# A change to a kernel

A Trainium2 kernel in raw Bass. Each change is traced through the code before it is run; then its result is given, and at the end why.

## The inputs

From the reference program:

~~~python
kernel_name = 'mk_macaron_d1_jaxref_r8_0ead74'
~~~

The reference program's inputs, by name, type and shape:

~~~text
L0_attn_x: float32 [32, 256, 128]
L0_attn_W_in: float32 [772, 128]
L0_attn_conv_w: float32 [512, 4]
L0_attn_conv_b: float32 [512]
L0_attn_dt_bias: float32 [4]
L0_attn_A_log: float32 [4]
L0_attn_Dskip: float32 [4]
L0_attn_norm_w: float32 [256]
L0_attn_W_out: float32 [128, 256]
L0_attn_ln_g: float32 [128]
L0_attn_ln_b: float32 [128]
L0_ffn_Wr: float32 [128, 8]
L0_ffn_br: float32 [8]
L0_ffn_W1: float32 [8, 128, 256]
L0_ffn_b1: float32 [8, 256]
L0_ffn_W2: float32 [8, 256, 128]
L0_ffn_b2: float32 [8, 128]
~~~

## The kernel

This version passes the check below. Parts that the changes do not touch are left out, as marked.

~~~python
from contextlib import ExitStack
import concourse.bass as bass
from concourse import mybir
ALU = mybir.AluOpType
ACT = mybir.ActivationFunctionType
AX = mybir.AxisListType
F32 = mybir.dt.float32
BF16 = mybir.dt.bfloat16
I32 = mybir.dt.int32
ENGINE = mybir.EngineType
P = 128
D = 128
D_INNER = 256
NHEADS = 4
HEADDIM = D_INNER // NHEADS
NSTATE = 128
D_CONV = 4
NEXP = 8
FF = 256
EPS = 1e-5
SEQ = 256
CH = SEQ // P
BW = 4
TW = BW * CH
ROWS_BOUND = (2 * TW * P + NEXP * (P - 1)) // P
GROUP = 4
IN_FLIGHT = 3
RING = GROUP * IN_FLIGHT
NB = -(-ROWS_BOUND // RING) * RING
GROUPS = NB // GROUP
ROUNDS = NB // RING
ZCOL, XCOL, DTCOL = 0, D_INNER, 2 * D_INNER + 2 * NSTATE
NPROJ = DTCOL + NHEADS
MAGIC = 0x5F3759DF
HUGE = 3.0e38
class Chain:
    def __init__(self, eng, sem, base):
        self.eng, self.sem, self.base, self.k = eng, sem, base, 0
# ... lines 39 to 41 left out
    def settle(self):
        self.eng.wait_ge(self.sem, self.base + self.k)
    def link(self, ins):
        self.mark(ins)
        yield
        self.settle()
def advance(side, pieces=1):
    for _ in range(pieces):
        next(side, None)
def finish(side):
    for _ in side:
        pass
RSQRT_STEPS = 12
DISPATCH_STEPS = 2 * TW + 1 + RSQRT_STEPS + 30
MIX0_STEPS = 3 * TW + 2 * RSQRT_STEPS + 17
SCAN_STEPS = 2 * BW + 1 + RSQRT_STEPS
COMBINE_STEPS = TW
def build_program(nc, x, w_in_t, conv_w, conv_b, dt_bias, a_log, dskip, norm_w, w_out_t,
                  ln_g, ln_b, wr, br, w1, b1, w2, b2, out):
    n_seq = x.shape[0]
    NT = n_seq * SEQ // P
    NW = NT // TW
# ... lines 64 to 66 left out
    sorted_in = [nc.dram_tensor(f"sorted_in{p}", [NB * P, D], F32, kind="Internal").ap() for p in range(2)]
    sorted_out = [nc.dram_tensor(f"sorted_out{p}", [NB * P, D], F32, kind="Internal").ap() for p in range(2)]
    cs_dram = nc.dram_tensor("cs_rows", [CH * BW * NHEADS, P], F32, kind="Internal").ap()
    with ExitStack() as ctx:
        def sb(name, shape, dt=F32):
            return ctx.enter_context(nc.sbuf_tensor(name, shape, dt))
        def sem(name):
            return ctx.enter_context(nc.semaphore(name))
        ident = sb("ident", [P, P])
        upper = sb("upper", [P, P])
        below_bf = sb("below_bf", [P, P], BF16)
        ones = sb("ones", [P, P])
        ones_bf = sb("ones_bf", [P, P], BF16)
        causal = sb("causal", [P, 3, P])
# ... lines 81 to 86 left out
        w_out_sb = sb("w_out_sb", [P, 2, D])
        conv_w_sb = sb("conv_w_sb", [P, 4, D_CONV])
        conv_b_sb = sb("conv_b_sb", [P, 4])
        dtb_sb = sb("dtb_sb", [P, NHEADS])
# ... lines 91 to 100 left out
        X = sb("X", [P, NT, D])
# ... lines 102 to 152 left out
        cs_t = sb("cs_t", [P, CH * BW * NHEADS])
        ncs_t = sb("ncs_t", [P, CH, BW, NHEADS])
        cs_r = sb("cs_r", [CH * BW * NHEADS, P])
        csb = sb("csb", [P, CH, BW * NHEADS, P])
        acc = sb("acc", [P, 2, 2 * SEQ])
        xbc = sb("xbc", [P, 4, BW * SEQ])
        zs = sb("zs", [P, 2, BW * SEQ])
        xdt = sb("xdt", [P, 2, CH, NHEADS, HEADDIM])
        gm = sb("gm", [P, 2, 3, P])
        decay = sb("decay", [P, 2, 3 * NHEADS * P])
        yz = sb("yz", [P, 2, 2, SEQ])
        sq = sb("sq", [P, 2, SEQ])
        ss = sb("ss", [P, 2, SEQ])
        o_sb = sb("o_sb", [P, BW, 2 * D + 2 * 64])
        bank = [ctx.enter_context(nc.psum_tensor(f"bank{i}", [P, 512], F32)) for i in range(8)]
        def per_pass(name):
            return [sem(f"{name}_pass{p}") for p in range(2)]
        def per_group(name):
            return [[sem(f"{name}_pass{p}_group{s}") for s in range(IN_FLIGHT)] for p in range(2)]
        weights_loaded = sem("weights_loaded")
        pool_consts = sem("pool_consts")
        pool_fill = sem("pool_fill")
        sorted_zeroed = sem("sorted_zeroed")
        fixed_dve = sem("fixed_dve")
# ... lines 177 to 227 left out
        p_zs = sem("p_zs")
        b_chain = sem("b_chain")
        b_T = sem("b_T")
        b_G = sem("b_G")
        b_xdt = sem("b_xdt")
        b_gm = sem("b_gm")
        b_decay = sem("b_decay")
        b_mix = sem("b_mix")
        b_Y = sem("b_Y")
        b_yz = sem("b_yz")
        b_sq = sem("b_sq")
        b_ss = sem("b_ss")
        b_O = sem("b_O")
        b_o = sem("b_o")
        b_x = sem("b_x")
        WEIGHT_DMAS = 17
        POOL_CONSTS = 10
        def consts_ready(eng):
            eng.wait_ge(weights_loaded, 16 * WEIGHT_DMAS)
            eng.wait_ge(pool_consts, POOL_CONSTS)
            eng.wait_ge(fixed_dve, 3)
            eng.wait_ge(fixed_act, 1)
        def step_past(eng, marker):
            eng.sem_inc(marker, 1)
# ... lines 252 to 254 left out
        def decay_view(s):
            first = s[:, 0:NHEADS * SEQ].rearrange("p (h l) -> p h l", h=NHEADS)
            second = s[:, NHEADS * SEQ:].rearrange("p (h l) -> p h l", h=NHEADS)
            return first, second
        FIRST, LOOP_FROM, LOOP_TO, LAST = -2, 2, NW - 2, NW + 1
        def has(v):
            return not isinstance(v, int) or 0 <= v < NW
        def count(v):
            return min(max(v, 0), NW) if isinstance(v, int) else v
        def wait_past(eng, semaphore, value):
            if not isinstance(value, int) or value > 0:
                eng.wait_ge(semaphore, value)
        def run_steps(eng, step):
            for k in range(FIRST, LOOP_FROM):
                step(k)
            with eng.Fori(LOOP_FROM, LOOP_TO) as k:
                step(k)
            for k in range(LOOP_TO, LAST + 1):
                step(k)
        block = ctx.enter_context(nc.Block())
        @block.sync
        def _(sp):
# ... lines 277 to 326 left out
            def experts(v, p, next_v):
                wait_sp(gathered[p], 256 * v)
                coming = experts_of(p, IN_FLIGHT)
                for g in range(GROUPS):
                    ahead = g + IN_FLIGHT
                    if ahead == GROUPS and next_v is not None:
                        sources_ready(next_v, 1 - p)
                        coming = experts_of(1 - p, 0)
                    store(v, p, g)
                    if ahead < GROUPS:
                        load(p, ahead, coming)
                        if ahead + 1 < GROUPS:
                            coming = experts_of(p, ahead + 1)
                    elif next_v is not None:
                        load(1 - p, ahead - GROUPS, coming)
                        if ahead + 1 < GROUPS + IN_FLIGHT:
                            coming = experts_of(1 - p, ahead + 1 - GROUPS)
            def step(k):
                if has(k + 1):
                    if not has(k - 2):
                        first_loads(k + 1, 0)
                    experts(k + 1, 0, None)
                if has(k - 2):
                    wait_sp(c_x[1], TW * (k - 1))
                    sp.dma_start(out_rows[:, bass.ds((k - 2) * TW, TW), :],
                                 X[:, bass.ds((k - 2) * TW, TW), :]).then_inc(out_stored, 16)
                if has(k + 3) and not (isinstance(k, int) and k < 0):
                    load_x(k + 3)
                if has(k - 1):
                    first_loads(k - 1, 1)
                    experts(k - 1, 1, k + 2 if has(k + 2) else None)
            for k in range(FIRST, LOOP_FROM):
                step(k)
# ... lines 360 to 365 left out
        def _(pool):
            pool.memset(wr_pad[:], 0.0).then_inc(pool_fill, 1)
            pool.memset(yg[:], 0.0).then_inc(pool_fill, 1)
            pool.memset(ident[:], 0.0).then_inc(pool_consts, 1)
            pool.memset(ones[:], 1.0).then_inc(pool_consts, 1)
            pool.memset(ones_bf[:], 1.0).then_inc(pool_consts, 1)
            pool.memset(causal[:, 1, :], 1.0).then_inc(pool_consts, 1)
            pool.wait_ge(pool_consts, 4)
            pool.affine_select(out=ident[:], in_=ident[:], compare_op=ALU.not_equal, fill=1.0, base=0,
                               pattern=[[-1, P]], channel_multiplier=1).then_inc(pool_consts, 1)
            for dst in (upper[:], causal[:, 0, :], causal[:, 2, :]):
                pool.affine_select(out=dst, in_=ones[:], compare_op=ALU.is_ge, fill=0.0, base=0,
                                   pattern=[[1, P]], channel_multiplier=-1).then_inc(pool_consts, 1)
            pool.affine_select(out=below_bf[:], in_=ones_bf[:], compare_op=ALU.is_ge, fill=0.0, base=-1,
                               pattern=[[1, P]], channel_multiplier=-1).then_inc(pool_consts, 1)
            def numbers(dst, parts, base, pattern, n):
                if n:
                    pool.wait_ge(pool_fill, 2 + 2 * n)
                pool.iota(itmp[0:parts, 0:dst.free_size()], pattern=pattern, base=base,
                          channel_multiplier=0).then_inc(pool_fill, 1)
                pool.wait_ge(pool_fill, 3 + 2 * n)
                pool.tensor_copy(dst, itmp[0:parts, 0:dst.free_size()]).then_inc(pool_fill, 1)
            numbers(expert_rev[:].rearrange("p i e -> p (i e)"), P, NEXP, [[0, TW], [-1, NEXP]], 0)
            numbers(tile_start[:].rearrange("p e j -> p (e j)"), P, 0, [[0, NEXP], [P, TW]], 1)
            numbers(block_no[:].rearrange("p k e -> p (k e)"), 1, 0, [[1, NB], [0, NEXP]], 2)
            pool.memset(not_first[:], 1.0).then_inc(pool_fill, 1)
            pool.wait_ge(pool_fill, 9)
            pool.memset(not_first[:, :, 0:1], 0.0).then_inc(pool_consts, 1)
            pool.wait_ge(sorted_zeroed, 16 * 2 * -(-NB // (2 * TW)))
            def scatter(v, p):
                pool.wait_ge(d_plan[p], v + 1)
                wait_past(pool, e_T[p], v * NB)
                step_past(pool, pool_past)
                for k in range(2):
                    for i in range(TW):
                        pool.indirect_dma_start(
                            out=sorted_in[p], out_offset=bass.IndirectOffsetOnAxis(ap=idx[:, p, k, i:i + 1], axis=0),
                            in_=xn[:, p, i, :], in_offset=None).then_inc(scattered[p], 16)
            def gather(v, p, other):
                for s in range(IN_FLIGHT):
                    pool.wait_ge(y_stored[p][s], 16 * ROUNDS * (v + 1))
                wait_past(pool, c_x[p], TW * v)
                wait_past(pool, c_x[1 - p], TW * count(other))
                step_past(pool, pool_past)
                for k in range(2):
                    for i in range(TW):
                        pool.indirect_dma_start(
                            out=yg[:, k, i, :], out_offset=None, in_=sorted_out[p],
                            in_offset=bass.IndirectOffsetOnAxis(ap=idx[:, p, k, i:i + 1], axis=0)).then_inc(gathered[p], 16)
            def step(k):
                if has(k - 2):
                    gather(k - 2, 1, k + 1)
                if has(k + 1):
                    gather(k + 1, 0, k - 1)
                if has(k - 1):
                    scatter(k - 1, 1)
                if has(k + 2):
                    scatter(k + 2, 0)
            run_steps(pool, step)
        @block.scalar
        def _(act):
            act.wait_ge(weights_loaded, 16 * WEIGHT_DMAS)
            act.activation(aneg_sb[:], aneg_sb[:], ACT.Exp).then_inc(fixed_act, 1)
            consts_ready(act)
            def route(v, p):
                for half in range(2):
                    act.wait_ge(d_T[p], 2 * v + half + 1)
                    act.activation(xnT[:, 512 * half:512 * half + 512], bank[6][:], ACT.Copy).then_inc(d_xT[p], 1)
                    yield
                act.wait_ge(d_margin[p], v + 1)
                act.activation(ex[:], dm[:], ACT.Exp).then_inc(d_exp[p], 1)
            def prepare(v):
                for half in range(2):
                    act.wait_ge(m_T, 2 * v + half + 1)
                    act.activation(unT[:, 512 * half:512 * half + 512], bank[6][:], ACT.Identity,
                                   bias=lnb_sb[:], scale=lng_sb[:]).then_inc(m_uT, 1)
                    yield
                act.wait_ge(m_abs, v + 1)
                act.activation(dte[:], dta[:], ACT.Exp, scale=-1.0).then_inc(m_exp, 1)
                yield
                act.wait_ge(m_one, v + 1)
                act.activation(dtl[:], dtu[:], ACT.Ln).then_inc(m_log, 1)
                yield
                act.wait_ge(m_csT, v + 1)
                wait_past(act, cs_loaded, 16 * v)
                act.activation(cs_r[:], bank[7][0:CH * BW * NHEADS, 0:P], ACT.Copy).then_inc(m_csr, 1)
                act.wait_ge(m_csr, v + 1)
                act.dma_start(cs_dram, cs_r[:]).then_inc(cs_stored, 16)
                yield
                act.wait_ge(cs_stored, 16 * (v + 1))
                act.dma_start(csb[:].rearrange("p c k l -> p (c k l)"),
                              cs_dram.rearrange("r l -> (r l)").partition_broadcast(P)).then_inc(cs_loaded, 16)
            def experts(v, p, done, side, at):
                for q in range(2):
                    wait_past(act, e_Y[q], NB * done[q])
                def take_x(b):
                    act.wait_ge(e_T[p], v * NB + b + 1)
                    if b >= 2:
                        act.wait_ge(e_H[p], v * NB + b - 1)
                    act.activation(xbT[:, b % 2, :], bank[b % 2][:, 0:P], ACT.Copy).then_inc(e_xT[p], 1)
                def hidden(b):
                    act.wait_ge(e_H[p], v * NB + b + 1)
                    if b >= 2:
                        act.wait_ge(e_Y[p], v * NB + b - 1)
                    for f in range(2):
                        ins = act.activation(hb[:, b % 2, f, :], bank[2 + b % 2][:, P * f:P * f + P], ACT.Relu,
                                             bias=w1b[:, b % RING, FF + f:FF + f + 1])
                    ins.then_inc(e_h[p], 1)
                take_x(0)
                for b in range(NB):
                    if b + 1 < NB:
                        take_x(b + 1)
                    hidden(b)
                    advance(side, at.count(b))
                finish(side)
            def project(w):
                def silu(k):
# ... lines 483 to 485 left out
                for q in range(2):
                    for i in range(4):
# ... lines 488 to 491 left out
                        act.activation(acc[:, k % 2, :], bank[k % 4][:], ACT.Identity, bias=conv_b_sb[:, i:i + 1],
                                       scale=conv_w_sb[:, i, D_CONV - 1:D_CONV]).then_inc(p_acc, 1)
                        if k >= 1:
                            silu(k - 1)
# ... lines 496 to 500 left out
            def mixer(w, side):
                def decays(j):
                    if j == 0:
                        act.wait_ge(cs_loaded, 16 * (w + 1))
                    wait_past(act, b_Y, BW * w + j - 1)
                    first, second = decay_view(decay[:, j % 2, :])
                    for h in range(NHEADS):
                        act.activation(first[:, h, :].rearrange("p (c l) -> p c l", c=CH),
                                       csb[:, :, j * NHEADS + h, :], ACT.Exp,
                                       bias=ncs_t[:, 0, j, h:h + 1]).then_inc(b_decay, 1)
                    for h in range(NHEADS):
                        act.activation(second[:, h, :], csb[:, 1, j * NHEADS + h, :], ACT.Exp,
                                       bias=ncs_t[:, 1, j, h:h + 1]).then_inc(b_decay, 1)
                def square(j):
                    act.wait_ge(b_yz, BW * w + j + 1)
                    wait_past(act, b_ss, BW * w + j)
                    act.activation(sq[:], yz[:, j % 2], ACT.Square).then_inc(b_sq, 1)
                def take_out(j):
                    act.wait_ge(b_O, BW * w + j + 1)
                    act.activation(o_sb[:, j, :], bank[4 + j % 2][:, 0:2 * D + 2 * 64], ACT.Copy).then_inc(b_o, 1)
                project(w)
                advance(side)
                decays(0)
                advance(side)
                wait_past(act, b_x, TW * w)
                for j in range(BW):
                    if j + 1 < BW:
                        decays(j + 1)
                    square(j)
                    if j >= 1:
                        take_out(j - 1)
                    if j == 1:
                        advance(side)
                take_out(BW - 1)
                finish(side)
            def step(k):
                side = route(k - 1, 1) if has(k - 1) else iter(())
                if has(k + 1):
                    experts(k + 1, 0, (count(k + 1), count(k - 1)), side, ROUTE_AT)
                finish(side)
                side = route(k + 2, 0) if has(k + 2) else iter(())
                if has(k):
                    mixer(k, side)
                finish(side)
                side = prepare(k + 1) if has(k + 1) else iter(())
                if has(k - 1):
                    experts(k - 1, 1, (count(k + 2), count(k - 1)), side, PREPARE_AT)
                finish(side)
            ROUTE_AT = (8, 9, 15)
            PREPARE_AT = (14, 16, 17, 18, 22)
            run_steps(act, step)
        @block.tensor
        def _(pe):
            consts_ready(pe)
            def small_banks_free(plans0, plans1, prepared):
                wait_past(pe, d_plan[0], count(plans0))
                wait_past(pe, d_plan[1], count(plans1))
                wait_past(pe, m_chain, count(prepared) * MIX0_STEPS)
                wait_past(pe, m_csr, count(prepared))
            def route(v, p, used):
                small_banks_free(*used)
                for half in range(2):
                    if half == 1:
                        pe.wait_ge(d_xT[p], 2 * v + 1)
                    pe.wait_ge(d_xn[p], TW * v + 4 * half + 4)
                    for i in range(4):
                        mm = pe.transpose(bank[6][:, P * i:P * i + P], xn[:, p, 4 * half + i, :], ident[:])
                    mm.then_inc(d_T[p], 1)
                    yield
                for half in range(2):
                    pe.wait_ge(d_xT[p], 2 * v + half + 1)
                    for i in range(4 * half, 4 * half + 4):
                        mm = pe.matmul(bank[7][:, 64 * i:64 * i + 64], xnT[:, P * i:P * i + P], wr_pad[:],
                                       start=True, stop=True)
                mm.then_inc(d_logits[p], 1)
                yield
                pe.wait_ge(d_chosen[p], v + 1)
                by_expert = chosen[:].rearrange("p i e -> p e i")
                pe.matmul(bank[6][:, 0:64], below_bf[:], by_expert, start=True, stop=True)
                pe.matmul(bank[6][:, 64:128], ones_bf[:], by_expert, start=True, stop=True).then_inc(d_rank[p], 1)
            def prepare(v, used):
                small_banks_free(*used)
                for half in range(2):
                    pe.wait_ge(m_u, TW * v + 4 * half + 4)
                    if half == 1:
                        pe.wait_ge(m_uT, 2 * v + 1)
                    for i in range(4):
                        mm = pe.transpose(bank[6][:, P * i:P * i + P], un[:, 4 * half + i, :], ident[:])
                    mm.then_inc(m_T, 1)
                    yield
                pe.wait_ge(m_uT, 2 * v + 2)
                for i in range(TW):
                    mm = pe.matmul(bank[7][:, 64 * i:64 * i + 64], unT[:, P * i:P * i + P],
                                   w_in_sb[:, NPROJ - 64:NPROJ], start=True, stop=True)
                mm.then_inc(m_dt, 1)
                yield
                pe.wait_ge(m_a, v + 1)
                half = BW * NHEADS
                a_rows = a_t[:].rearrange("p c j h -> p (c j h)")
                pe.matmul(bank[6][:, 0:2 * half], upper[:], a_rows, start=True, stop=False)
                pe.matmul(bank[6][:, half:2 * half], ones[:], a_rows[:, 0:half], start=False,
                          stop=True).then_inc(m_cs, 1)
                yield
                pe.wait_ge(m_cst, v + 1)
                pe.transpose(bank[7][0:2 * half, 0:P], cs_t[:], ident[:]).then_inc(m_csT, 1)
# ... lines 606 to 609 left out
            def experts(v, p, done, side, at):
                banks_free(done)
                pe.wait_ge(d_plan[p], v + 1)
                def turn_x(b):
                    if b % GROUP == 0:
                        pe.wait_ge(xb_loaded[p][b % RING // GROUP], 16 * (ROUNDS * v + b // RING + 1))
                    if b >= 2:
                        pe.wait_ge(e_xT[p], v * NB + b - 1)
                    pe.transpose(bank[b % 2][:, 0:P], xb[:, b % RING, :], ident[:]).then_inc(e_T[p], 1)
                def up(b):
                    if b % GROUP == 0:
                        pe.wait_ge(w1_loaded[p][b % RING // GROUP], 16 * GROUP * (ROUNDS * v + b // RING + 1))
                    pe.wait_ge(e_xT[p], v * NB + b + 1)
                    if b >= 2:
                        pe.wait_ge(e_h[p], v * NB + b - 1)
                    for f in range(2):
                        mm = pe.matmul(bank[2 + b % 2][:, P * f:P * f + P], w1b[:, b % RING, P * f:P * f + P],
                                       xbT[:, b % 2, :], start=True, stop=True)
                        if f == 0:
                            numbers[b % 2] = expert_of(ENGINE.PE, p, b)
                    mm.then_inc(e_H[p], 1)
                def down(b):
                    e = numbers[b % 2]
                    pe.wait_ge(e_h[p], v * NB + b + 1)
                    if b >= 2:
                        pe.wait_ge(e_y[p], v * NB + b - 1)
                    for f in range(2):
                        mm = pe.matmul(bank[4 + b % 2][:, 0:P], hb[:, b % 2, f, :],
                                       w2_sb[:, bass.ds(2 * e + f, 1), :].rearrange("p a d -> p (a d)"),
                                       start=(f == 0), stop=(f == 1))
                    mm.then_inc(e_Y[p], 1)
                numbers = [None, None]
                turn_x(0)
                turn_x(1)
                up(0)
                for b in range(NB):
                    if b + 2 < NB:
                        turn_x(b + 2)
                    if b >= 1:
                        down(b - 1)
                    if b + 1 < NB:
                        up(b + 1)
                    advance(side, at.count(b))
                down(NB - 1)
                finish(side)
            def mixer(w, done, side):
                banks_free(done)
                for q in range(2):
                    for i in range(4):
# ... lines 659 to 661 left out
                        pe.matmul(bank[k % 4][:], w_in_sb[:, XCOL + P * i:XCOL + P * i + P],
                                  unT[:, 512 * q:512 * q + 512], start=True, stop=True).then_inc(p_xbc, 1)
                    for m in range(2):
                        if q == 1:
                            pe.wait_ge(p_zs, 4 * w + m + 1)
                        pe.matmul(bank[4 + m][:], w_in_sb[:, ZCOL + P * m:ZCOL + P * m + P],
                                  unT[:, 512 * q:512 * q + 512], start=True, stop=True).then_inc(p_z, 1)
                def sources(j):
                    wait_past(pe, b_xdt, BW * w + j)
                    for c in range(CH):
                        for m in range(2):
                            t = SEQ * j + P * c
                            mm = pe.transpose(bank[0][:, 256 * c + P * m:256 * c + P * m + P],
                                              xbc[:, m, t:t + P], ident[:])
                    mm.then_inc(b_T, 1)
                    wait_past(pe, b_gm, BW * w + j)
                    t = SEQ * j
                    pe.matmul(bank[1][:, 0:SEQ], xbc[:, 2, t:t + P], xbc[:, 3, t:t + SEQ], start=True, stop=True)
                    pe.matmul(bank[1][:, SEQ:SEQ + P], xbc[:, 2, t + P:t + SEQ], xbc[:, 3, t + P:t + SEQ],
                              start=True, stop=True).then_inc(b_G, 1)
                def outputs(j):
                    pe.wait_ge(b_mix, 2 * (BW * w + j + 1))
                    wait_past(pe, b_yz, BW * w + j - 1)
                    first, second = decay_view(decay[:, j % 2, :])
                    for h in range(NHEADS):
                        a = HEADDIM * (h % 2)
                        o = bank[2 + j % 2][a:a + HEADDIM, SEQ * (h // 2):SEQ * (h // 2) + SEQ]
                        pe.matmul(o, xdt[:, j % 2, 0, h, :], first[:, h, :], start=True, stop=False)
                        mm = pe.matmul(o[:, P:SEQ], xdt[:, j % 2, 1, h, :], second[:, h, :], start=False, stop=True)
                    mm.then_inc(b_Y, 1)
                def project_out(j):
                    pe.wait_ge(b_ss, BW * w + j + 1)
                    wait_past(pe, b_o, BW * w + j - 1)
                    o = bank[4 + j % 2]
                    for c in range(CH):
                        for m in range(2):
                            pe.matmul(o[:, D * c:D * c + D], yz[:, j % 2, m, P * c:P * c + P], w_out_sb[:, m, :],
                                      start=(m == 0), stop=(m == 1))
                        mm = pe.matmul(o[:, 2 * D + 64 * c:2 * D + 64 * c + 64], ss[:, j % 2, P * c:P * c + P],
                                       ones[:, 0:64], start=True, stop=True)
                    mm.then_inc(b_O, 1)
                advance(side)
                pe.wait_ge(p_silu, 8 * (w + 1))
                pe.wait_ge(p_tap, 8 * (w + 1))
                sources(0)
                advance(side)
                sources(1)
                advance(side)
                outputs(0)
                for j in range(BW):
                    if j + 2 < BW:
                        sources(j + 2)
                    if j + 1 < BW:
                        outputs(j + 1)
                    project_out(j)
                    if j == 1:
                        advance(side)
                finish(side)
            def step(k):
                side = route(k - 1, 1, (k + 2, k - 1, k + 1)) if has(k - 1) else iter(())
                if has(k + 1):
                    experts(k + 1, 0, (count(k + 1), count(k - 1), count(k)), side, ROUTE_AT)
                finish(side)
                side = route(k + 2, 0, (k + 2, k, k + 1)) if has(k + 2) else iter(())
                if has(k):
                    mixer(k, (count(k + 2), count(k - 1), count(k)), side)
                finish(side)
                side = prepare(k + 1, (k + 3, k, k + 1)) if has(k + 1) else iter(())
                if has(k - 1):
                    experts(k - 1, 1, (count(k + 2), count(k - 1), count(k + 1)), side, PREPARE_AT)
                finish(side)
            ROUTE_AT = (8, 9, 10, 15)
            PREPARE_AT = (14, 16, 17, 20, 22)
            run_steps(pe, step)
        @block.vector
        def _(dve):
            dve.wait_ge(weights_loaded, 16 * WEIGHT_DMAS)
            dve.wait_ge(fixed_act, 1)
            dve.tensor_scalar(aneg_sb[:], aneg_sb[:], -1.0, None, ALU.mult).then_inc(fixed_dve, 1)
            for m in range(2):
                dve.tensor_scalar(w_out_sb[:, m, :], w_out_sb[:, m, :], normw_sb[:, m:m + 1], None,
                                  ALU.mult).then_inc(fixed_dve, 1)
            consts_ready(dve)
            def rsqrt(ch, bufs):
# ... lines 746 to 760 left out
                    ch.mark(dve.bn_stats(stats[:, i, :], x_tile(v, i)))
                    yield
                ch.settle()
                step_past(dve, dve_past)
                for i in range(TW):
                    ch.mark(dve.bn_aggr(mv[:, i, :], stats[:, i, :]))
                    yield
                ch.settle()
                yield from ch.link(dve.tensor_scalar(rs_v[:], mv[:, :, 1], EPS, None, ALU.add))
            def over_experts(a):
                return a.unsqueeze(2).broadcast_to([P, TW, NEXP])
            def route(v, p, between):
                if p == 0:
                    dve.wait_ge(x_loaded, 16 * (v + 1))
                    step_past(dve, dve_past)
                ch = Chain(dve, d_chain[p], v * DISPATCH_STEPS)
                yield from moments(ch, v)
                yield from rsqrt(ch, rs)
                y = rs_y[:].bitcast(F32)
                wait_past(dve, scattered[p], 256 * v)
                for i in range(TW):
                    dve.tensor_scalar(xn[:, p, i, :], x_tile(v, i), mv[:, i, 0:1], y[:, i:i + 1],
                                      ALU.subtract, ALU.mult).then_inc(d_xn[p], 1)
                    yield
                dve.wait_ge(d_logits[p], v + 1)
                logits = bank[7][:].rearrange("p (i e) -> p i e", i=TW)[:, :, 0:NEXP]
                yield from ch.link(dve.tensor_tensor(lg[:], logits, br_sb[:].unsqueeze(1).broadcast_to([P, TW, NEXP]),
                                                     ALU.add))
                src = lg
                for k in range(2):
                    yield from ch.link(dve.tensor_reduce(mx[:, 2 * k, :], src[:], AX.X, ALU.max))
                    yield from ch.link(dve.tensor_tensor(sc[:], src[:], over_experts(mx[:, 2 * k, :]), ALU.is_equal))
                    yield from ch.link(dve.tensor_tensor(sc[:], sc[:], expert_rev[:], ALU.mult))
                    yield from ch.link(dve.tensor_reduce(mx[:, 2 * k + 1, :], sc[:], AX.X, ALU.max))
                    yield from ch.link(dve.tensor_tensor(oh[:, k], expert_rev[:], over_experts(mx[:, 2 * k + 1, :]),
                                                         ALU.is_equal))
                    if k == 0:
                        yield from ch.link(dve.scalar_tensor_tensor(lg2[:], oh[:, 0], -HUGE, lg[:], ALU.mult, ALU.add))
                        src = lg2
                dve.tensor_tensor(chosen[:], oh[:, 0], oh[:, 1], ALU.add).then_inc(d_chosen[p], 1)
                dve.tensor_tensor(dm[:], mx[:, 2, :], mx[:, 0, :], ALU.subtract).then_inc(d_margin[p], 1)
                yield
                yield from between
                dve.wait_ge(d_exp[p], v + 1)
                yield from ch.link(dve.tensor_scalar(rs_t[:], ex[:], 2.0, 2.0, ALU.mult, ALU.add))
                yield from ch.link(dve.reciprocal(gate[:, p, 0, :], rs_t[:]))
                ch.mark(dve.tensor_tensor(gate[:, p, 1, :], gate[:, p, 0, :], ex[:], ALU.mult))
                yield
                dve.wait_ge(d_rank[p], v + 1)
                before = bank[6][:, 0:64].rearrange("p (e i) -> p e i", e=NEXP)
                total = bank[6][:, 64:128].rearrange("p (e i) -> p e i", e=NEXP)
                yield from ch.link(dve.tensor_tensor_scan(incl[:].rearrange("p e i -> p (e i)"),
                                                          not_first[:].rearrange("p e i -> p (e i)"),
                                                          bank[6][:, 64:128], 0.0, ALU.mult, ALU.add))
# ... lines 815 to 818 left out
                yield from ch.link(dve.tensor_reduce(nblk[:], cmp[:], AX.X, ALU.add))
                yield from ch.link(dve.tensor_tensor_scan(bend[:], ones[:, 0:NEXP], nblk[:], 0.0, ALU.mult, ALU.add))
                yield from ch.link(dve.tensor_tensor(bstart[:], bend[:], nblk[:], ALU.subtract))
                yield from ch.link(dve.scalar_tensor_tensor(rank[:], bstart[:].unsqueeze(2).broadcast_to([P, NEXP, TW]),
# ... lines 823 to 835 left out
                step_past(dve, dve_past)
            def combine(v, p):
                ch = Chain(dve, c_chain[p], v * COMBINE_STEPS)
                dve.wait_ge(gathered[p], 256 * (v + 1))
                for i in range(TW):
                    ch.mark(dve.scalar_tensor_tensor(x_tile(v, i), yg[:, 0, i, :], gate[:, p, 0, i:i + 1],
                                                     x_tile(v, i), ALU.mult, ALU.add))
                    yield
                ch.settle()
                for i in range(TW):
                    dve.scalar_tensor_tensor(x_tile(v, i), yg[:, 1, i, :], gate[:, p, 1, i:i + 1],
                                             x_tile(v, i), ALU.mult, ALU.add).then_inc(c_x[p], 1)
                    yield
                dve.wait_ge(c_x[p], TW * (v + 1))
                step_past(dve, dve_past)
                assert ch.k == COMBINE_STEPS
            def prepare(v):
                ch = Chain(dve, m_chain, v * MIX0_STEPS)
                step_past(dve, dve_past)
# ... lines 855 to 905 left out
            def experts(v, p, done, side, rate):
                def rows(b):
                    e = numbers[b % 2]
                    dve.wait_ge(e_Y[p], v * NB + b + 1)
                    s = b % RING
                    if b % GROUP == 0 and b >= RING:
                        dve.wait_ge(y_stored[p][s // GROUP], 16 * (ROUNDS * v + b // RING))
                    elif b % GROUP == 0:
                        for q in range(2):
                            wait_past(dve, y_stored[q][s // GROUP], 16 * ROUNDS * done[q])
                    dve.tensor_tensor(yb[:, s, :].unsqueeze(1), bank[4 + b % 2][:, 0:P].unsqueeze(1),
                                      b2_sb[:, bass.ds(e, 1), :], ALU.add).then_inc(e_y[p], 1)
                dve.wait_ge(d_plan[p], v + 1)
                step_past(dve, dve_past)
                numbers = [expert_of(ENGINE.DVE, p, 0), None]
                for b in range(NB):
                    rows(b)
                    if b + 1 < NB:
                        numbers[(b + 1) % 2] = expert_of(ENGINE.DVE, p, b + 1)
                    advance(side, rate[b])
                finish(side)
            def mixer(w, side):
                for q in range(2):
                    for i in range(4):
                        k = 4 * q + i
                        dve.wait_ge(p_acc, 8 * w + k + 1)
                        a = acc[:, k % 2, :].rearrange("p (j t) -> p j t", j=2)
                        v = bank[k % 4][:].rearrange("p (j t) -> p j t", j=2)
                        for back in range(1, D_CONV):
                            if back > 1:
                                dve.wait_ge(p_older, 16 * w + 2 * k + back - 1)
                            ins = dve.scalar_tensor_tensor(
                                a[:, :, back:], v[:, :, :SEQ - back], conv_w_sb[:, i, D_CONV - 1 - back:D_CONV - back],
                                a[:, :, back:], ALU.mult, ALU.add)
                            ins.then_inc(p_older if back < D_CONV - 1 else p_tap, 1)
                            if k > 0:
                                advance(side, 2 if back < D_CONV - 1 else 1)
                def weights(j):
                    dve.wait_ge(b_T, BW * w + j + 1)
                    wait_past(dve, b_Y, BW * w + j - 1)
                    dve.tensor_tensor(xdt[:, j % 2], bank[0][:].rearrange("p (c h d) -> p c h d", c=CH, h=NHEADS),
                                      dt_t[:, :, j, :].unsqueeze(3).broadcast_to([P, CH, NHEADS, HEADDIM]),
                                      ALU.mult).then_inc(b_xdt, 1)
                    dve.wait_ge(b_G, BW * w + j + 1)
                    dve.tensor_tensor(gm[:, j % 2].rearrange("p a l -> p (a l)"), bank[1][:, 0:3 * P],
                                      causal[:].rearrange("p a l -> p (a l)"), ALU.mult).then_inc(b_gm, 1)
                    advance(side, 2)
                    dve.wait_ge(b_gm, BW * w + j + 1)
                    dve.wait_ge(b_decay, 8 * (BW * w + j + 1))
                    mixing = decay_view(decay[:, j % 2, :])
                    g = gm[:, j % 2].rearrange("p a l -> p (a l)")
                    for part, cols in ((0, slice(0, SEQ)), (1, slice(SEQ, 3 * P))):
                        n = cols.stop - cols.start
                        dve.scalar_tensor_tensor(mixing[part], mixing[part], 1.0,
                                                 g[:, cols].unsqueeze(1).broadcast_to([P, NHEADS, n]),
                                                 ALU.min, ALU.mult).then_inc(b_mix, 1)
                    advance(side, 4 if j >= 2 else 0)
                def gated(j):
                    dve.wait_ge(b_Y, BW * w + j + 1)
                    wait_past(dve, b_O, BW * w + j - 1)
                    for m in range(2):
                        t = slice(SEQ * j, SEQ * j + SEQ)
                        ch.mark(dve.scalar_tensor_tensor(yz[:, j % 2, m, :], xbc[:, m, t], dskip_sb[:, m:m + 1],
                                                         bank[2 + j % 2][:, SEQ * m:SEQ * m + SEQ], ALU.mult, ALU.add))
                    advance(side, 2)
                    ch.settle()
                    dve.tensor_tensor(yz[:, j % 2], yz[:, j % 2], zs[:, :, SEQ * j:SEQ * j + SEQ],
                                      ALU.mult).then_inc(b_yz, 1)
                    advance(side, 2)
                def squares(j):
                    dve.wait_ge(b_sq, BW * w + j + 1)
                    dve.tensor_tensor(ss[:, j % 2, :], sq[:, 0, :], sq[:, 1, :],
                                      ALU.add).then_inc(b_ss, 1)
                    advance(side, 2)
                def last_norm():
                    dve.wait_ge(b_o, BW * (w + 1))
                    sums = o_sb[:, :, 2 * D:].rearrange("p j (c e) -> p j c e", c=CH)[:, :, :, 0]
                    yield from ch.link(dve.tensor_scalar(fin_v[:].rearrange("p (j c) -> p j c", j=BW), sums,
                                                         1.0 / D_INNER, EPS, ALU.mult, ALU.add))
                    yield from rsqrt(ch, fin)
                    y = fin_y[:].bitcast(F32)
                    for i in range(TW):
                        dve.scalar_tensor_tensor(x_tile(w, i), o_sb[:, i // CH, D * (i % CH):D * (i % CH) + D],
                                                 y[:, i:i + 1], x_tile(w, i), ALU.mult, ALU.add).then_inc(b_x, 1)
                    dve.wait_ge(b_x, TW * (w + 1))
                    step_past(dve, dve_past)
                ch = Chain(dve, b_chain, w * SCAN_STEPS)
                dve.wait_ge(p_zs, 4 * (w + 1))
                weights(0)
                for j in range(BW):
                    if j + 1 < BW:
                        weights(j + 1)
                    gated(j)
                    squares(j)
                for _ in last_norm():
                    advance(side)
                assert ch.k == SCAN_STEPS, ch.k
                finish(side)
            def step(k):
                idle = iter(range(2 * TW))
                late = combine(k - 2, 1) if has(k - 2) else idle
                side = route(k - 1, 1, late) if has(k - 1) else late
                if has(k + 1):
                    experts(k + 1, 0, (count(k + 1), count(k - 1)), side, ROUTE_RATE)
                finish(side)
                idle = iter(range(2 * TW))
                late = combine(k + 1, 0) if has(k + 1) else idle
                side = route(k + 2, 0, late) if has(k + 2) else late
                if has(k):
                    mixer(k, side)
                finish(side)
                side = prepare(k + 1) if has(k + 1) else iter(())
                if has(k - 1):
                    experts(k - 1, 1, (count(k + 2), count(k - 1)), side, PREPARE_RATE)
                finish(side)
            ROUTE_RATE = [5] * 7 + [2, 0, 0, 0] + [4] * (NB - 11)
            PREPARE_RATE = [4] * NB
            run_steps(dve, step)
def kernel(**inputs):
    import numpy as np
    import concourse.bacc as bacc
    from concourse.bass_utils import run_bass_kernel_spmd
    def col(v, m):
        v = np.asarray(v)
        return np.ascontiguousarray(np.moveaxis(v.reshape(m, P, *v.shape[1:]), 0, 1))
    a = {k.removeprefix("L0_"): np.asarray(v) for k, v in inputs.items()}
    arrays = {
        "x": a["attn_x"], "w_in_t": np.ascontiguousarray(a["attn_W_in"].T),
# ... lines 1034 to 1042 left out
    args = {n: nc.dram_tensor(f"in_{n}", v.shape, mybir.dt.from_np(v.dtype), kind="ExternalInput").ap()
            for n, v in arrays.items()}
    out = nc.dram_tensor("out", a["attn_x"].shape, F32, kind="ExternalOutput").ap()
# ... lines 1046 to 1049 left out
~~~

## The check

Each version is built for the chip and then run in the instruction-level simulator with its race detector on. The run must end, and the outputs must be finite and agree with the reference within bounds. A version can fail by a data race, a semaphore race, a deadlock, NaN or inf, wrong values, a read of memory that it has not written, or a refusal by the build. The simulator fills memory that was never written with NaN and refuses most reads of bytes that still belong to an earlier tile. The race detector takes semaphore waits and drains, with what follows from them, as order. Queue order serves between TensorE's matmuls and transposes, except in the row-tile case below; on another engine it does not order a compute instruction's write after an earlier compute instruction's read, whatever the distance. It also counts as data races, when nothing orders them, two engines on one PSUM bank and 32-partition quadrant, reads included; two matmuls from different row tiles of one tiling mode into one bank and quadrant; and two Pool instructions in which different Q7 cores both read or both write the same 16 partitions, the cores being counted from each operand's start partition. A wait on an engine's compute instruction covers its earlier compute instructions. Most reads of SBUF or PSUM bytes last written under another tensor's name are refused, padding included.

## Change 1, to the kernel above

~~~diff
--- before.py
+++ after.py
@@ -1,4 +1,5 @@
 from contextlib import ExitStack
+from itertools import chain
 import concourse.bass as bass
 from concourse import mybir
 ALU = mybir.AluOpType
@@ -161,8 +162,7 @@
         gm = sb("gm", [P, 2, 3, P])
         decay = sb("decay", [P, 2, 3 * NHEADS * P])
         yz = sb("yz", [P, 2, 2, SEQ])
-        sq = sb("sq", [P, 2, SEQ])
-        ss = sb("ss", [P, 2, SEQ])
+        sq = sb("sq", [P, 2, 2, SEQ])
         o_sb = sb("o_sb", [P, BW, 2 * D + 2 * 64])
         bank = [ctx.enter_context(nc.psum_tensor(f"bank{i}", [P, 512], F32)) for i in range(8)]
         def per_pass(name):
@@ -236,7 +236,6 @@
         b_Y = sem("b_Y")
         b_yz = sem("b_yz")
         b_sq = sem("b_sq")
-        b_ss = sem("b_ss")
         b_O = sem("b_O")
         b_o = sem("b_o")
         b_x = sem("b_x")
@@ -434,6 +433,7 @@
                     yield
                 act.wait_ge(d_margin[p], v + 1)
                 act.activation(ex[:], dm[:], ACT.Exp).then_inc(d_exp[p], 1)
+                yield
             def prepare(v):
                 for half in range(2):
                     act.wait_ge(m_T, 2 * v + half + 1)
@@ -513,15 +513,13 @@
                                        bias=ncs_t[:, 1, j, h:h + 1]).then_inc(b_decay, 1)
                 def square(j):
                     act.wait_ge(b_yz, BW * w + j + 1)
-                    wait_past(act, b_ss, BW * w + j)
-                    act.activation(sq[:], yz[:, j % 2], ACT.Square).then_inc(b_sq, 1)
+                    wait_past(act, b_O, BW * w + j - 1)
+                    act.activation(sq[:, j % 2], yz[:, j % 2], ACT.Square).then_inc(b_sq, 1)
                 def take_out(j):
                     act.wait_ge(b_O, BW * w + j + 1)
                     act.activation(o_sb[:, j, :], bank[4 + j % 2][:, 0:2 * D + 2 * 64], ACT.Copy).then_inc(b_o, 1)
                 project(w)
-                advance(side)
                 decays(0)
-                advance(side)
                 wait_past(act, b_x, TW * w)
                 for j in range(BW):
                     if j + 1 < BW:
@@ -529,25 +527,24 @@
                     square(j)
                     if j >= 1:
                         take_out(j - 1)
-                    if j == 1:
-                        advance(side)
+                advance(side)
                 take_out(BW - 1)
-                finish(side)
+                advance(side)
             def step(k):
                 side = route(k - 1, 1) if has(k - 1) else iter(())
                 if has(k + 1):
                     experts(k + 1, 0, (count(k + 1), count(k - 1)), side, ROUTE_AT)
                 finish(side)
-                side = route(k + 2, 0) if has(k + 2) else iter(())
+                side = route(k + 2, 0) if has(k + 2) else iter(range(3))
                 if has(k):
                     mixer(k, side)
-                finish(side)
-                side = prepare(k + 1) if has(k + 1) else iter(())
+                if has(k + 1):
+                    side = chain(side, prepare(k + 1))
                 if has(k - 1):
                     experts(k - 1, 1, (count(k + 2), count(k - 1)), side, PREPARE_AT)
                 finish(side)
             ROUTE_AT = (8, 9, 15)
-            PREPARE_AT = (14, 16, 17, 18, 22)
+            PREPARE_AT = (4, 17, 19, 20, 21, 23)
             run_steps(act, step)
         @block.tensor
         def _(pe):
@@ -578,6 +575,7 @@
                 by_expert = chosen[:].rearrange("p i e -> p e i")
                 pe.matmul(bank[6][:, 0:64], below_bf[:], by_expert, start=True, stop=True)
                 pe.matmul(bank[6][:, 64:128], ones_bf[:], by_expert, start=True, stop=True).then_inc(d_rank[p], 1)
+                yield
             def prepare(v, used):
                 small_banks_free(*used)
                 for half in range(2):
@@ -690,23 +688,21 @@
                         mm = pe.matmul(o[:, P:SEQ], xdt[:, j % 2, 1, h, :], second[:, h, :], start=False, stop=True)
                     mm.then_inc(b_Y, 1)
                 def project_out(j):
-                    pe.wait_ge(b_ss, BW * w + j + 1)
+                    pe.wait_ge(b_sq, BW * w + j + 1)
                     wait_past(pe, b_o, BW * w + j - 1)
                     o = bank[4 + j % 2]
                     for c in range(CH):
                         for m in range(2):
                             pe.matmul(o[:, D * c:D * c + D], yz[:, j % 2, m, P * c:P * c + P], w_out_sb[:, m, :],
                                       start=(m == 0), stop=(m == 1))
-                        mm = pe.matmul(o[:, 2 * D + 64 * c:2 * D + 64 * c + 64], ss[:, j % 2, P * c:P * c + P],
-                                       ones[:, 0:64], start=True, stop=True)
+                        for m in range(2):
+                            mm = pe.matmul(o[:, 2 * D + 64 * c:2 * D + 64 * c + 64], sq[:, j % 2, m, P * c:P * c + P],
+                                           ones[:, 0:64], start=(m == 0), stop=(m == 1))
                     mm.then_inc(b_O, 1)
-                advance(side)
                 pe.wait_ge(p_silu, 8 * (w + 1))
                 pe.wait_ge(p_tap, 8 * (w + 1))
                 sources(0)
-                advance(side)
                 sources(1)
-                advance(side)
                 outputs(0)
                 for j in range(BW):
                     if j + 2 < BW:
@@ -714,24 +710,24 @@
                     if j + 1 < BW:
                         outputs(j + 1)
                     project_out(j)
-                    if j == 1:
+                    if j >= BW - 2:
                         advance(side)
-                finish(side)
+                advance(side)
             def step(k):
                 side = route(k - 1, 1, (k + 2, k - 1, k + 1)) if has(k - 1) else iter(())
                 if has(k + 1):
                     experts(k + 1, 0, (count(k + 1), count(k - 1), count(k)), side, ROUTE_AT)
                 finish(side)
-                side = route(k + 2, 0, (k + 2, k, k + 1)) if has(k + 2) else iter(())
+                side = route(k + 2, 0, (k + 2, k, k + 1)) if has(k + 2) else iter(range(4))
                 if has(k):
                     mixer(k, (count(k + 2), count(k - 1), count(k)), side)
-                finish(side)
-                side = prepare(k + 1, (k + 3, k, k + 1)) if has(k + 1) else iter(())
+                if has(k + 1):
+                    side = chain(side, prepare(k + 1, (k + 3, k, k + 1)))
                 if has(k - 1):
                     experts(k - 1, 1, (count(k + 2), count(k - 1), count(k + 1)), side, PREPARE_AT)
                 finish(side)
             ROUTE_AT = (8, 9, 10, 15)
-            PREPARE_AT = (14, 16, 17, 20, 22)
+            PREPARE_AT = (4, 17, 19, 20, 22, 23)
             run_steps(pe, step)
         @block.vector
         def _(dve):
@@ -769,7 +765,7 @@
                 yield from ch.link(dve.tensor_scalar(rs_v[:], mv[:, :, 1], EPS, None, ALU.add))
             def over_experts(a):
                 return a.unsqueeze(2).broadcast_to([P, TW, NEXP])
-            def route(v, p, between):
+            def route(v, p, early, late):
                 if p == 0:
                     dve.wait_ge(x_loaded, 16 * (v + 1))
                     step_past(dve, dve_past)
@@ -782,6 +778,7 @@
                     dve.tensor_scalar(xn[:, p, i, :], x_tile(v, i), mv[:, i, 0:1], y[:, i:i + 1],
                                       ALU.subtract, ALU.mult).then_inc(d_xn[p], 1)
                     yield
+                yield from early
                 dve.wait_ge(d_logits[p], v + 1)
                 logits = bank[7][:].rearrange("p (i e) -> p i e", i=TW)[:, :, 0:NEXP]
                 yield from ch.link(dve.tensor_tensor(lg[:], logits, br_sb[:].unsqueeze(1).broadcast_to([P, TW, NEXP]),
@@ -800,7 +797,7 @@
                 dve.tensor_tensor(chosen[:], oh[:, 0], oh[:, 1], ALU.add).then_inc(d_chosen[p], 1)
                 dve.tensor_tensor(dm[:], mx[:, 2, :], mx[:, 0, :], ALU.subtract).then_inc(d_margin[p], 1)
                 yield
-                yield from between
+                yield from late
                 dve.wait_ge(d_exp[p], v + 1)
                 yield from ch.link(dve.tensor_scalar(rs_t[:], ex[:], 2.0, 2.0, ALU.mult, ALU.add))
                 yield from ch.link(dve.reciprocal(gate[:, p, 0, :], rs_t[:]))
@@ -938,8 +935,6 @@
                                 a[:, :, back:], v[:, :, :SEQ - back], conv_w_sb[:, i, D_CONV - 1 - back:D_CONV - back],
                                 a[:, :, back:], ALU.mult, ALU.add)
                             ins.then_inc(p_older if back < D_CONV - 1 else p_tap, 1)
-                            if k > 0:
-                                advance(side, 2 if back < D_CONV - 1 else 1)
                 def weights(j):
                     dve.wait_ge(b_T, BW * w + j + 1)
                     wait_past(dve, b_Y, BW * w + j - 1)
@@ -959,7 +954,7 @@
                         dve.scalar_tensor_tensor(mixing[part], mixing[part], 1.0,
                                                  g[:, cols].unsqueeze(1).broadcast_to([P, NHEADS, n]),
                                                  ALU.min, ALU.mult).then_inc(b_mix, 1)
-                    advance(side, 4 if j >= 2 else 0)
+                    advance(side, 4)
                 def gated(j):
                     dve.wait_ge(b_Y, BW * w + j + 1)
                     wait_past(dve, b_O, BW * w + j - 1)
@@ -971,11 +966,6 @@
                     ch.settle()
                     dve.tensor_tensor(yz[:, j % 2], yz[:, j % 2], zs[:, :, SEQ * j:SEQ * j + SEQ],
                                       ALU.mult).then_inc(b_yz, 1)
-                    advance(side, 2)
-                def squares(j):
-                    dve.wait_ge(b_sq, BW * w + j + 1)
-                    dve.tensor_tensor(ss[:, j % 2, :], sq[:, 0, :], sq[:, 1, :],
-                                      ALU.add).then_inc(b_ss, 1)
                     advance(side, 2)
                 def last_norm():
                     dve.wait_ge(b_o, BW * (w + 1))
@@ -996,30 +986,29 @@
                     if j + 1 < BW:
                         weights(j + 1)
                     gated(j)
-                    squares(j)
                 for _ in last_norm():
                     advance(side)
                 assert ch.k == SCAN_STEPS, ch.k
-                finish(side)
             def step(k):
                 idle = iter(range(2 * TW))
-                late = combine(k - 2, 1) if has(k - 2) else idle
-                side = route(k - 1, 1, late) if has(k - 1) else late
+                nothing = iter(())
+                other = combine(k - 2, 1) if has(k - 2) else idle
+                side = route(k - 1, 1, nothing, other) if has(k - 1) else other
                 if has(k + 1):
                     experts(k + 1, 0, (count(k + 1), count(k - 1)), side, ROUTE_RATE)
                 finish(side)
                 idle = iter(range(2 * TW))
-                late = combine(k + 1, 0) if has(k + 1) else idle
-                side = route(k + 2, 0, late) if has(k + 2) else late
+                other = combine(k + 1, 0) if has(k + 1) else idle
+                side = route(k + 2, 0, other, nothing) if has(k + 2) else other
                 if has(k):
                     mixer(k, side)
-                finish(side)
-                side = prepare(k + 1) if has(k + 1) else iter(())
+                if has(k + 1):
+                    side = chain(side, prepare(k + 1))
                 if has(k - 1):
                     experts(k - 1, 1, (count(k + 2), count(k - 1)), side, PREPARE_RATE)
                 finish(side)
             ROUTE_RATE = [5] * 7 + [2, 0, 0, 0] + [4] * (NB - 11)
-            PREPARE_RATE = [4] * NB
+            PREPARE_RATE = [5] * NB
             run_steps(dve, step)
 def kernel(**inputs):
     import numpy as np
~~~

### Trace

1. The diff in order.
- `chain` is imported.
- `ss` and `b_ss` go; `sq` becomes [P,2,2,SEQ], so SBUF use does not change.
- ACT `route` and PE `route` gain a final `yield`.
- ACT `square(j)` writes `sq[:, j % 2]` and waits on `b_O`; the ACT mixer has two advances, both near the end.
- `finish(side)` between mixer and second expert pass goes on ACT, PE and DVE; `prepare` is chained behind the rest of `route`. PREPARE_AT becomes (4,17,19,20,21,23) on ACT and (4,17,19,20,22,23) on PE.
- PE `project_out` waits on `b_sq` and sums squares with two accumulating matmuls; the PE mixer advances after j=2, after j=3 and at the end.
- DVE `route` takes `early` and `late`; `squares` goes; convolution advances go; the advance in `weights` is always 4; PREPARE_RATE is 5.

2. Constants. TW=8, ROWS_BOUND=3064//128=23, NB=24, RING=12, GROUPS=6, ROUNDS=2.

3. Is `sq` safe as two slots? For j=0 and 1 the slots are 0 and 1; `square(2)` rewrites slot 0 after `wait_past(act, b_O, BW * w + j - 1)`, i.e. BW*w+1, so `project_out(0)`, slot 0's reader, has ended. `square(0)` of the next window rewrites slot 0 after b_O >= 4(w+1)-1, which covers `project_out(2)`; `square(1)` waits for 4(w+1) and covers j=3. The reader waits `b_sq >= BW*w+j+1`. Closed.

4. Removing `squares` removes DVE's wait on `b_sq`. Who now orders `gated(j)` writing `yz[:, j % 2]` after ACT's read in `square(j-2)`? `gated` waits b_O >= BW*w+j-1, meaning `project_out(j-2)` finished; that had itself waited on `b_sq`. The order follows through PE.

5. Accumulation in bank 4/5. The Trainium skill (PSUM) says a starting matmul clears the written bits, not data, of the whole bank on its quadrants. Groups here open and close one at a time: D*c with m=0,1, then 2D+64c with m=0,1. No group is interrupted, and the sum over m equals the old `ss` sum. Both operands are fp32 SBUF. Values hold.

6. DVE pieces in a middle mixer. With R yields in `rsqrt` (partly left out, taken as RSQRT_STEPS=12): `weights` gives 6 each, 24; `gated` gives 4 each, 16; `last_norm` gives 1+R. The total is 41+R. `route(k+2,0)` up to the logits wait needs 17 (moments) + R + 8 (xn) + 16 (combine) = 41+R. So the mixer stops exactly before `dve.wait_ge(d_logits[p], v + 1)`.

7. Can the mixer lock? PE's first transposes follow `project_out(2)` and need d_xn = 8v+4, piece 33 when R=12. Emitted counts are 32 after `weights(3)`, 34 halfway through `gated(2)`, 36 after it. `project_out(2)` already needs `gated(2)`. The second half needs piece 37, emitted in `gated(3)`, which waits for b_O 2 and b_Y 4, both before PE's first side piece or independent of the second. ACT's first copy follows `square(3)` and `take_out(2)`; it needs PE's first half, placed before `project_out(3)`. `take_out(3)` then precedes ACT's second copy, and PE's logits follow. No cycle.

8. Piece 38 opens `combine(k+1,0)`, whose wait is `gathered[0]`, before `b_yz` of j=3. The gather needs stores of `experts(k+1, 0)` and c_x counts from combines already issued by DVE in that earlier pass or before it. It needs nothing from `mixer(k)`. Closed.

9. Does `early` disturb gates? `combine` reads `gate[:, 0]`, and `route(k+2,0)` rewrites it later. `combine` ends in `dve.wait_ge(c_x[p], TW * (v + 1))`, so the reads have completed before the write. It also precedes `prepare(k+1)`, which needs the combined X.

10. Start of `experts(k-1,1)`. At 5 per block, pieces 54-58 follow rows(0), 59-63 rows(1), 64-68 rows(2). Chosen/margin is piece 66; the d_exp wait is at 67. ACT's exp is at b=4 after `hidden(4)`, needing e_H 5 and e_Y 3, i.e. PE's up(4) and down(2) at b=3; down(2) needs e_y 1. rows(3) is not required. The d_rank wait is at piece 70, after rows(3), which needs down(3), issued at PE b=4 before the rank piece. Rank needs only d_chosen. No lock.

11. SP at g=3 calls `sources_ready(next_v, 1 - p)` before storing group 3, and now route(k+2,0) finishes inside this pass. Could DVE need that store? DVE rows at b=12,16,20 wait for groups 0,1,2; loads 3,4,5 were issued at g=0,1,2. The current pass needs nothing SP does after g=3. The body of `sources_ready` is left out. On printed lines it cannot lock.

12. PE's `prepare` at b=17 waits for m_u = 8v+4. PE has issued down(16), so DVE can issue rows 0..16 and 17*5=85 pieces. Route's rest is about 31: 30 chain steps (59-29) plus the chosen yield. That leaves about 54 for `prepare` to reach its fourth m_u. The old schedule at b=14 allowed 14*4=56, so it bounds that place by 56 and no better; `prepare` is partly left out. This is the narrowest point.

13. The later points have similar allowances. Half 1 at PE 19 gives 95-31=64 against the old 64. m_a at PE 22 gives 110-31=79 against the old 80. For ACT, blocked after hidden(b), DVE may pass rows(b): m_abs at 20 gives 105-31=74 against 72; m_one at 21 gives 79 against 76. m_cst at PE 23 gives 115-31=84 against 88. The allowances almost match the old ones, lacking at most a few pieces; the visible 65 chain steps plus 8 m_u suggest m_cst near 73, well below 84. The hidden lines leave only the first point uncertain.

14. Piece alignment. ACT route has 3 pieces: two in the mixer, one at b=4. PE has 4: three, then rank at b=4. Added yields stop the advance at b=4 from merging with `prepare`. Fillers `range(3)` and `range(4)` keep that for k=NW-2, where DVE's combine ends within the mixer. At k=-2,-1,0 the last `finish(side)` issues everything in the same order on all engines.

15. Banks 6 and 7. Mixer and experts use banks 0-5; `prepare`'s `small_banks_free(k+3,k,k+1)` waits for d_plan[0] of route(k+2,0), so its matmuls cannot meet logits or rank reads.

16. Forecast. No race or wrong value was found. The riskiest new access is the rewrite of `sq[:, j % 2]`, closed by the `b_O` wait. What remains is a possible deadlock at PE b=17, where about 54 pieces are allowed and the old limit is 56. Matching allowances, and the exact 41+R count, point to a pass.

Verdict before the run: it passes the check (chance of passing: 71 in 100).

### Result

The version deadlocked.

~~~text
DeadlockException: Deadlock detected!
simulate(): machine quiescent with 7 timeline(s) still parked — deadlock:
  Core 0: PE waits for DVE, DVE waits for PE.
  The program has branches, so an instruction said to be still to come may never run.
  Core 0: PE is stuck at I-22385 (FusedRegOps, just before kernel.py:635): e_y_pass1 (Sem161) is 133 and must be >= 134. DVE I-20547 (TensorTensor, kernel.py:913) would add 1, but comes 3 instructions after I-20544, where DVE is stuck; 58 more instructions would add to it.
  Core 0: DVE is stuck at I-20544 (TensorTensor, kernel.py:875): m_dt (Sem173) is 7 and must be >= 8. PE I-13637 (Matmult, kernel.py:591) would add 1, but comes 67 instructions after I-22385, where PE is stuck.
  Core 0: PL is stuck at I-4260 (EventSemaphore, just after kernel.py:400): y_stored_pass1_group0 (Sem147) is 176 and must be >= 192. SP I-2858 (DMACopy, kernel.py:318) would add 16, but comes 1 instruction after I-2857, where SP is stuck; 4 more instructions would add to it.
  Core 0: ACT is stuck at I-6497 (EventSemaphore, just before kernel.py:471): e_H_pass1 (Sem155) is 137 and must be >= 138. PE I-13495 (Matmult, kernel.py:624) would add 1, but comes 7 instructions after I-22385, where PE is stuck; 54 more instructions would add to it.
  Core 0: SP is stuck at I-2857 (EventSemaphore, just before kernel.py:318): e_y_pass1 (Sem161) is 133 and must be >= 136. DVE I-20547 (TensorTensor, kernel.py:913) would add 1, but comes 3 instructions after I-20544, where DVE is stuck; 58 more instructions would add to it.
~~~

## Trying a fix

PE waits for `e_y_pass1` 134 = 24*5 + 14: `down(15)` of window 5, issued at b=16. So k=6. DVE has done rows 0 to 12 (133) and waits for `m_dt` 8, `prepare(7)`, which PE issues only at b=20. The route-less k=NW-2 (NW likely 8) gives PE and ACT fillers, but DVE only `combine`: its 16 pieces end inside the mixer's 53. `prepare` thus starts at rows(0), and `PREPARE_RATE` 5 reaches the `m_dt` wait in calls 61 to 65, after rows(12). With a route, about 31 pieces stand in front. Before b=20 PE needs rows(17), hence 85 calls without that wait. A repair must supply the missing route pieces on DVE; lowering the rate would starve the steady steps. The other two engines already have their fillers.

~~~diff
--- before.py
+++ after.py
@@ -1000,5 +1000,6 @@
                 idle = iter(range(2 * TW))
                 other = combine(k + 1, 0) if has(k + 1) else idle
-                side = route(k + 2, 0, other, nothing) if has(k + 2) else other
+                side = (route(k + 2, 0, other, nothing) if has(k + 2)
+                        else chain(other, range(DISPATCH_STEPS + 1 + TW)))
                 if has(k):
                     mixer(k, side)
~~~

The filler has 59 + 1 + 8 = 68 pieces; with `combine`, 84. The mixer takes 53, leaving 31, so the `m_dt` wait falls at call 92 or later, beyond the 85 calls before rows(17). The fourth `m_u` must still come by call 85, as in the looped steps, which had already run. The risk is a left-out route line that makes the real remainder shorter than 31, or a later wait at the tail. Fillers touch no memory, so no new race is expected. Chance of passing: 86 in 100.

The patched version passed the check.

The run confirms that the padding on DVE ends the deadlock at k=NW-2, and it shows no later fault; the patched version was not run on a chip. This cures the fault and adds no wait. It gives up only early `prepare` work in that one step. The mixer's 53 and the remainder of 31 rest on `rsqrt` and `route` lines left out in part, so 68 is not shown to be the exact count. The try's "A repair must supply the missing route pieces on DVE" is too strong: the step only has to keep `prepare` back far enough, and rates of its own for that step were not tried.

## Why change 1 failed

The deciding rule comes from the code's in-order waits: on one engine a piece that waits holds back each row behind it. A wait for PE's third `prepare` piece, at b=20, may therefore not stand before a row that PE needs to reach b=20. `down(19)` needs rows 0 to 17.

Before the change, `finish(side)` made `prepare` start at the pass's first piece in every step, and its rate of 4, with PE's `m_dt` piece at b=17, suited that start. The change tuned the rate of 5 and the new place b=20 to a start behind the rest of `route`, which k=NW-2 lacks. A chip would hang too (not run): the Trainium skill's page on hangs lists unsatisfiable semaphore waits.

The trace in hindsight. Step 14 met the place and passed it: "Fillers `range(3)` and `range(4)` keep that for k=NW-2, where DVE's combine ends within the mixer." Those fillers are on ACT and PE. The diff leaves DVE's side unpadded there, so the fact noted meant that DVE's `prepare` starts about 31 pieces early.

Steps 12 and 13 counted only whether DVE could get far enough before PE or ACT needed it, with "Route's rest is about 31" assumed throughout. The opposite bound was never tested: DVE must not reach the `m_dt` wait before `rows(17)` is issued, so not before piece 86. `prepare`'s 65 chain steps and 8 `m_u` pieces, about 73, fit wholly before 86 when no route remains. That already showed the danger without the hidden lines. The suspected place, PE at b=17, was not reached in the failing step; PE stopped at b=16. So step 12's "This is the narrowest point" and step 13's "The hidden lines leave only the first point uncertain" were false. The patched version pads DVE's side and passes with the same rates.

To carry over. When a change lets one side generator run on into the next and retunes per-engine advance schedules, recount every trip where a `has(...)` guard removes a piece, on each engine. Check that no wait comes too early as well as that none comes too late.
